# A change to a kernel

A Trainium2 kernel in Tile. Each change is traced through the code before it is run; then its result is given, and at the end why.

## The inputs

The reference program's inputs, by name, type and shape:

~~~text
L0_attn_x: float32 [8, 512, 256]
L0_attn_conv_w: float32 [256, 1, 3]
L0_attn_maa_x: float32 [256]
L0_attn_maa_w: float32 [256]
L0_attn_maa_k: float32 [256]
L0_attn_maa_v: float32 [256]
L0_attn_maa_r: float32 [256]
L0_attn_maa_g: float32 [256]
L0_attn_maa_w1: float32 [256, 160]
L0_attn_maa_w2: float32 [5, 32, 256]
L0_attn_time_decay: float32 [256]
L0_attn_decay_w1: float32 [256, 64]
L0_attn_decay_w2: float32 [64, 256]
L0_attn_Wr: float32 [256, 256]
L0_attn_Wk: float32 [256, 256]
L0_attn_Wv: float32 [256, 256]
L0_attn_Wg: float32 [256, 256]
L0_attn_Wo: float32 [256, 256]
L0_attn_ln_w: float32 [256]
L0_attn_ln_b: float32 [256]
L0_attn_gate_w: float32 [256, 256]
L0_attn_gate_b: float32 [256]
L0_ffn_Wg: float32 [8, 256]
L0_ffn_W1: float32 [8, 704, 256]
L0_ffn_W2: float32 [8, 704, 256]
L0_ffn_W3: float32 [8, 256, 704]
L1_attn_norm1_w: float32 [256]
L1_attn_norm2_w: float32 [256]
L1_attn_g_wq: float32 [256, 256]
L1_attn_g_kv_down: float32 [256, 64]
L1_attn_g_k_up: float32 [64, 64]
L1_attn_g_v_up: float32 [64, 64]
L1_attn_g_wo: float32 [256, 256]
L1_attn_l_wq: float32 [256, 256]
L1_attn_l_wk: float32 [256, 64]
L1_attn_l_wv: float32 [256, 64]
L1_attn_l_wo: float32 [256, 256]
L1_ffn_router_w: float32 [16, 256]
L1_ffn_correction_bias: float32 [16]
L1_ffn_gate_w: float32 [16, 256, 64]
L1_ffn_up_w: float32 [16, 256, 64]
L1_ffn_down_w: float32 [16, 64, 256]
L1_ffn_shared_gate_w: float32 [512, 256]
L1_ffn_shared_up_w: float32 [512, 256]
L1_ffn_shared_down_w: float32 [256, 512]
~~~

## The kernel

This version passes the check below. Parts that the changes do not touch are left out, as marked.

~~~python
from contextlib import ExitStack
import numpy as np
import concourse.bass as bass
import concourse.tile as tile
from concourse import mybir
from concourse._compat import with_exitstack
F32 = mybir.dt.float32
I32 = mybir.dt.int32
AF = mybir.ActivationFunctionType
ALU = mybir.AluOpType
AX = mybir.AxisListType
PSUM = bass.MemoryType.PSUM
DRAM = bass.MemoryType.DRAM
ENG = mybir.EngineType
PINNED = {ENG.PE, ENG.DVE, ENG.Activation, ENG.SP}
P = 128
B, T, D = 8, 512, 256
NC = D // P
NT = T // P
H = 16
HD = 16
PAD = 2
E0, H0 = 8, 704
NJ0 = H0 // P
CH = 256
NS = CH // P
TOP0 = 2
NCH = B * T * TOP0 // CH + E0 - 1
NSLOT = NCH * CH
NTT = B * NT
# ... lines 31 to 38 left out
FMAX = float(np.finfo(np.float32).max)
VECS = (
    "conv0", "conv1", "conv2", "maa_x", "maa_w", "maa_k", "maa_v", "maa_r", "maa_g",
    "time_decay", "ln_w", "ln_b", "gate_b", "norm1_w", "norm2_w",
)
VEC = {n: i for i, n in enumerate(VECS)}
_C = {}
# ... lines 46 to 52 stand in the diff
    _C[_n] = (_at, _at + _w)
    _at += _w
NCONST = _at
FIRST_L1 = _C["tri16"][0]
def constants():
    f = np.float32
    p, q = np.arange(P)[:, None], np.arange(P)[None, :]
    out = np.zeros((P, NCONST), f)
    def put(name, a):
        lo, hi = _C[name]
        out[:, lo:hi] = np.broadcast_to(np.asarray(a, f).reshape(-1, hi - lo), (P, hi - lo))
    put("ident", p == q)
    put("take", np.arange(32 + 24)[None, :] == 24 + p // HD)
    block = (p % 8 == q % 8).astype(f) / HD
    put("mean", block)
    put("center", (p == q).astype(f) - block)
    for name, n in (("tri8", E0), ("tri16", E1), ("tri4", G1)):
        put(name, np.arange(n)[None, :] < np.arange(n)[:, None])
# ... lines 71 to 77 stand in the diff
    put("band", (gap >= 0) & (gap < WIN))
    for s, base in (("g", 1000000.0), ("l", 10000.0)):
        inv = f(1.0) / f(base) ** (np.arange(0, HD, 2, dtype=f) / f(HD))
        ang = np.arange(T, dtype=f)[:, None] * inv[None, :]
        cos = np.repeat(np.cos(ang), 2, axis=1)
        sin = np.stack([-np.sin(ang), np.sin(ang)], axis=-1).reshape(T, HD)
        for name, a in ((f"cos_{s}", cos), (f"sin_{s}", sin)):
            put(name, a.reshape(NT, P, HD).transpose(1, 0, 2).reshape(P, NT * HD))
    return out
def by_value():
    row = np.arange(D)
    c, g, s, hh = row // P, row % P // 32, row % 32 // 8, row % 8
    return c * P + hh * HD + 4 * s + g
def bc(ap, axis, n):
    shape = list(ap.shape)
    shape.insert(axis, n)
    return ap.unsqueeze(axis).to_broadcast(shape)
def tokens(x):
    return x.rearrange("(n p) d -> p n d", p=P)
def then(*gens):
    for gen in gens:
        yield from gen
class Turns:
    def __init__(self):
        self.running = []
    def add(self, *gens):
        self.running += gens
    def turn(self):
        for gen in list(self.running):
            if next(gen, self) is self:
                self.running.remove(gen)
    def finish(self):
        while self.running:
            self.turn()
@with_exitstack
def two_layers(ctx: ExitStack, tc: tile.TileContext, a: dict, out: bass.AP):
    nc = tc.nc
    vec_e, act_e, pool_e, pe = nc.vector, nc.scalar, nc.gpsimd, nc.tensor
    const = ctx.enter_context(tc.tile_pool(name="const", bufs=1))
    stream = ctx.enter_context(tc.tile_pool(name="stream", bufs=1, space=DRAM))
    small = ctx.enter_context(tc.tile_pool(name="small", bufs=2))
    hold = ctx.enter_context(tc.tile_pool(name="hold", bufs=1))
    shares_at = ctx.enter_context(tc.tile_pool(name="shares", bufs=3, space=DRAM))
    def held(i, shape, name):
        return hold.tile(shape, F32, tag=f"held{i}", name=name)
    cst = const.tile([P, FIRST_L1], F32, name="cst")
    act_e.dma_start(cst, a["cst"][:, :FIRST_L1])
    C = {n: cst[:, lo:hi] for n, (lo, hi) in _C.items() if hi <= FIRST_L1}
# ... lines 126 to 135 left out
        C[n] = cstr[:, _C[n][0] - first1 : _C[n][1] - first1]
    def V(name, c):
        return vecs[:, VEC[name], c : c + 1]
    vec_e.tensor_scalar(
        vecs[:, VEC["conv1"], :], vecs[:, VEC["conv1"], :], 1.0, None, ALU.subtract
    )
    after = [stream.tile([T, D], F32, name=f"after{b}", tag=f"after{b}") for b in range(B)]
    outs = stream.tile([NSLOT, D], F32, name="outs")
    slot = [const.tile([P, NTT], I32, name=f"slot{i}", tag=f"slot{i}") for i in range(2)]
    wslot = [const.tile([P, NTT], F32, name=f"wslot{i}", tag=f"wslot{i}") for i in range(2)]
    mhalf = const.tile([P, NT * (H + KVH)], F32, name="mhalf")
    pool_e.memset(mhalf, -0.5)
    geps = const.tile([P, 1], F32, name="geps")
    vec_e.memset(geps, 1e-05 * 8.0**2)
    def rsqrt(o, x, n):
        pool_e.tensor_tensor(o, x, mhalf[:, :n], ALU.pow)
    def layer_norm(dst, src, tag):
        st = small.tile([P, NT, 6], F32, tag="bnst", name=f"bnst_{tag}")
        mv = small.tile([P, NT, 2], F32, tag="bnmv", name=f"bnmv_{tag}")
        for t in range(NT):
            vec_e.bn_stats(st[:, t, :], src[:, t, :])
            vec_e.bn_aggr(mv[:, t, :], st[:, t, :])
# ... lines 158 to 163 stand in the diff
            )
    def chosen(dst, s, n, k, tri, temp, tag):
        rows = s.shape[1]
        gt = temp([P, rows, n, n], f"gt{n}", f"gt{n}_{tag}")
        eq = temp([P, rows, n, n], f"eq{n}", f"eq{n}_{tag}")
        other, own = bc(s, 2, n), bc(s, 3, n)
        vec_e.tensor_tensor(gt, other, own, ALU.is_gt)
        vec_e.tensor_tensor(eq, other, own, ALU.is_equal)
        vec_e.tensor_tensor(
            eq.rearrange("p r i j -> p r (i j)"), eq.rearrange("p r i j -> p r (i j)"),
            bc(tri, 1, rows), ALU.mult,
# ... lines 175 to 177 left out
        vec_e.tensor_scalar(dst, dst, float(k), None, ALU.is_lt)
    def transposed(bank, src, name):
        out = []
        for c in range(NC):
            ps = bank(f"{name}{c}")
# ... lines 183 to 188 left out
    done = set()
    def until(*what):
        while what not in done:
            yield
    own = {}
    place_of = {}
    def entry(b):
        if b >= 3:
            yield from until("out", b - 3)
        bank, temp = place_of["bank"], place_of["temp"]
        acc = held(b % 3, [P, NT, D], f"acc{b}")
        nc.sync.dma_start(acc, tokens(after[b]))
        for half in range(2):
            ys = []
            for t in range(2 * half, 2 * half + 2):
                n = b * NT + t
                for i in range(2):
                    y = temp([P, D], "y0", f"y0_{n}_{i}", 4)
                    pool_e.indirect_dma_start(
                        out=y, out_offset=None, in_=outs,
                        in_offset=bass.IndirectOffsetOnAxis(ap=slot[i][:, n : n + 1], axis=0),
                    )
                    ys.append((t, n, i, y))
            yield
            yield
            for t, n, i, y in ys:
                vec_e.scalar_tensor_tensor(
                    acc[:, t, :], y, wslot[i][:, n : n + 1], acc[:, t, :], ALU.mult, ALU.add
# ... lines 217 to 236 stand in the diff
        pss = transposed(bank, x, f"x_{b}")
        yield
        xT = held(6 + b % 2, [P, NC, T], f"xT_{b}")
        for c in range(NC):
            act_e.copy(xT[:, c, :], pss[c])
        own[b] = acc, x, xT
        done.add(("x", b))
        yield
        ps = bank(f"lg_{b}")
        for t in range(NT):
            for c in range(NC):
                pe.matmul(
                    ps[:, t * E1 : (t + 1) * E1], xT[:, c, t * P : (t + 1) * P], rtw[:, c, :],
# ... lines 250 to 252 left out
        def rt(n, tag):
            return small.tile([P, NT, n], F32, tag=tag, name=f"{tag}_{b}", bufs=1)
        s, sb, sel = rt(E1, "rs"), rt(E1, "rsb"), rt(E1, "rsel")
# ... lines 256 to 282 left out
        ps = bank(f"cT_{b}")
# ... lines 284 to 292 left out
    with ExitStack() as l0:
        l0.enter_context(tc.manual_schedule(engines=PINNED))
        keep = l0.enter_context(tc.tile_pool(name="keep0", bufs=1))
        rw = l0.enter_context(tc.tile_pool(name="rw", bufs=1))
        side = ExitStack()
        ew = side.enter_context(tc.tile_pool(name="ew", bufs=2, side="right"))
        hpool = side.enter_context(tc.tile_pool(name="h0", bufs=4, side="right"))
        ex = side.enter_context(tc.tile_pool(name="ex", bufs=2, side="right"))
        dram = l0.enter_context(tc.tile_pool(name="dram", bufs=2, space=DRAM))
        ps_gu = l0.enter_context(tc.tile_pool(name="ps_gu", bufs=4, space=PSUM))
        ps_rw = l0.enter_context(tc.tile_pool(name="ps_rw", bufs=2, space=PSUM))
        ps_e = l0.enter_context(tc.tile_pool(name="ps_e", bufs=1, space=PSUM))
        ps_s = l0.enter_context(tc.tile_pool(name="ps_s", bufs=1, space=PSUM))
        wmix = keep.tile([P, 6, NC, D], F32, name="wmix")
        act_e.dma_start(wmix, a["wmix"])
        m1w = keep.tile([P, NC, 160], F32, name="m1w")
        act_e.dma_start(m1w, a["maa_w1"])
        m2a = keep.tile([P, D], F32, name="m2a")
        act_e.dma_start(m2a, a["maa_w2"][0:P])
        m2b = keep.tile([96, D], F32, name="m2b")
        act_e.dma_start(m2b[64:, :], a["maa_w2"][P : P + 32])
        dw1 = keep.tile([P, NC, 64], F32, name="dw1")
        act_e.dma_start(dw1, a["decay_w1"])
        dw2 = keep.tile([64, D], F32, name="dw2")
# ... lines 317 to 335 stand in the diff
                ps = ps_gu.tile([P, T], F32, tag="gu", name=f"xt_{b}_{c}")
                for t in range(NT):
                    pe.transpose(
                        ps[:, t * P : (t + 1) * P], xn[:, t, c * P : (c + 1) * P], ident
                    )
                t = rw.tile([P, T], F32, tag="kv", name=f"xT_{b}_{c}", bufs=4)
                act_e.copy(t, ps)
                act_e.dma_start(lines[b][c * P : (c + 1) * P], t)
                xT.append(t)
            yield
            ps = ps_rw.tile([P, T], F32, tag="rw", name=f"sc_{b}")
            for t in range(NT):
                for c in range(NC):
                    pe.matmul(
                        ps[:, t * E0 : (t + 1) * E0], xT[c][:, t * P : (t + 1) * P], wg0[:, c, :],
                        start=c == 0, stop=c == NC - 1,
                    )
            yield
# ... lines 354 to 362 stand in the diff
                return x.rearrange("p t e -> p (t e)")
            n = NTT * E0
            one = tmp([P, P], "one", "gn")
            vec_e.memset(one, 1.0)
# ... lines 367 to 372 stand in the diff
                out=flat(upto), data0=C["fresh"], data1=flat(cnt), initial=0.0,
                op0=ALU.mult, op1=ALU.add,
            )
            nf = T * B // CH
            over = tmp([P, E0, nf], "over", "gn")
            vec_e.tensor_tensor(over, bc(upto[:, :, NTT - 1], 2, nf), bc(C["full"], 1, E0), ALU.is_gt)
            ch, chto = tmp([P, E0], "ch"), tmp([P, E0], "chto")
            vec_e.tensor_reduce(ch, over, AX.X, ALU.add)
            vec_e.tensor_tensor_scan(
# ... lines 382 to 393 stand in the diff
            vec_e.tensor_tensor(upto, upto, bc(chto, 2, NTT), ALU.add)
            pos = tmp([P, NTT, E0], "pos", "gn")
            vec_e.tensor_tensor(
                pos, ps[:, 0, :].rearrange("p (t e) -> p t e", e=E0),
                upto.rearrange("p e t -> p t e"), ALU.add,
            )
            at, low, high = tmp([P, NTT, E0], "at", "gt8"), tmp([P, NTT], "low"), tmp([P, NTT], "high")
            vec_e.tensor_scalar(at, pos, -1.0, float(NSLOT), ALU.mult, ALU.add)
            vec_e.tensor_tensor(at, at, pick0, ALU.mult)
            vec_e.tensor_reduce(low, at, AX.X, ALU.max)
            vec_e.tensor_scalar(low, low, -1.0, float(NSLOT), ALU.mult, ALU.add)
            vec_e.tensor_copy(slot[0], low)
# ... lines 406 to 428 stand in the diff
                out=w, out_offset=None, in_=of,
                in_offset=bass.IndirectOffsetOnAxis(ap=wrow[:, i : i + 1], axis=0),
            )
# ... lines 432 to 440 stand in the diff
            for c in range(NC):
                for n in range(NS):
                    pe.transpose(
                        ps[:, c, n * P : (n + 1) * P], xs[:, n, c * P : (c + 1) * P], ident
                    )
# ... lines 446 to 452 stand in the diff
                wd = weights(i, "wdn", a["w0_dn"], DN0, 1)
                xT = ex.tile([P, NC, CH], F32, tag="xT", name=f"xsT_{i}", bufs=1)
                act_e.copy(xT, xps)
                if i + 1 < NCH:
                    nxt = weights(i + 1, "wgu", a["w0_gu"], GU0, 2)
                    xs = load_slots(i + 1)
                yield
                def hidden(o, at):
                    for c in range(NC):
                        pe.matmul(
                            o, w[:, at + c * P : at + (c + 1) * P], xT[:, c, :],
                            start=c == 0, stop=c == NC - 1,
                        )
                hs = [hpool.tile([P, 2, CH], F32, tag="h", name=f"h_{i}_{j}") for j in range(3)]
                def product(j, g, u):
                    n = 2 - j // 2
                    vec_e.tensor_tensor(hs[j][:, :n, :], hs[j][:, :n, :], u[:, :n, :], ALU.mult)
                    if n == 1:
                        o = hs[j][64:, 1, :]
                        vec_e.tensor_tensor(o, o, g[64:, 1, :], ALU.mult)
                last = None
                for j in range(3):
                    g = ps_gu.tile([P, 2, CH], F32, tag="gu", name=f"g_{i}_{j}")
# ... lines 476 to 480 left out
                    u = ps_gu.tile([P, 2, CH], F32, tag="gu", name=f"u_{i}_{j}")
# ... lines 482 to 487 left out
                    last = g, u
                    yield
                if i + 1 < NCH:
                    ps = turned(i + 1, xs)
                product(2, *last)
                yield
                y = ps_gu.tile([P, NS, D], F32, tag="gu", name=f"y_{i}")
                for n in range(NS):
                    for j in range(NJ0 + 1):
                        lo = 64 * (j == NJ0)
                        pe.matmul(
                            y[:, n, :], hs[j // 2][lo:, j % 2, n * P : (n + 1) * P],
                            wd[lo:, j * D : (j + 1) * D], start=j == 0, stop=j == NJ0,
                        )
                        if j % 3 == 2:
                            yield
                ys = ex.tile([P, NS, D], F32, tag="ys", name=f"ys_{i}", bufs=1)
                act_e.copy(ys, y)
                pool_e.dma_start(
                    outs[i * CH : (i + 1) * CH].rearrange("(n p) d -> p n d", p=P), ys
# ... lines 508 to 529 stand in the diff
                        ps, wmix[:, w, c, co * P : (co + 1) * P], xs[c],
# ... lines 531 to 580 stand in the diff
                            pe.matmul(ps, m2a[rows, cols], t5a[rows, :], start=True, stop=True)
                        else:
                            pe.matmul(ps, m2b[64:, cols], t5b, start=True, stop=True)
# ... lines 584 to 667 stand in the diff
            kv = rw.tile([P, NV, T], F32, tag="kv", name=f"kv{c}{vg}_{b}", bufs=4)
# ... lines 669 to 675 stand in the diff
            todo = [(b, c, vg) for b in range(B) for c in range(NC) for vg in range(STEPS)]
            kvs = {todo[0]: spread(*todo[0])}
            late = []
            for n, (b, c, vg) in enumerate(todo):
                if c == vg == 0:
# ... lines 681 to 688 stand in the diff
                if len(late) == 2:
                    for sums in late:
                        sums()
# ... lines 692 to 698 stand in the diff
                    vec_e.tensor_tensor_scan(
                        out=kv[:, i, :], data0=qc, data1=kv[:, i, :], initial=0.0,
                        op0=ALU.mult, op1=ALU.add,
                    )
                    vec_e.tensor_tensor_scan(
                        out=kv[:, i, ::-1], data0=dc[:, ::-1], data1=kv[:, i, ::-1],
# ... lines 705 to 707 left out
                vec_e.tensor_tensor(kv, kv, bc(rc, 1, NV), ALU.mult)
                def sums(b=b, c=c, vg=vg, kv=kv, y=y, z=z, x=x):
                    for i in range(NV):
                        r0, at = (vg * NV + i) % 4 * 32, (vg * NV + i) // 4
                        pe.matmul(
                            y[r0 : r0 + 32, :], C["take"][:, 24 - 8 * at : 56 - 8 * at],
                            kv[:, i, :], start=at == 0, stop=at == 3, skip_group_check=True,
                        )
                    if vg == STEPS - 1:
                        turns.add(ending(b, c, y, z, x))
                late.append(sums)
                yield
# ... lines 720 to 726 stand in the diff
            vec_e.tensor_tensor(yg, sig[:, c, :], y, ALU.mult)
            yield
            yc = ps_e.tile([P, T], F32, tag="e", name=f"yc{c}_{b}")
            pe.matmul(yc, C["center"], yg, start=True, stop=True)
            yield
            sq = rw.tile([P, T], F32, tag="gn", name=f"sq{c}_{b}", bufs=2)
            act_e.activation(sq, yc, AF.Square)
            zc = z[:, c, :]
            act_e.copy(zc, yc)
            yield
            var = ps_rw.tile([P, NT, 8], F32, tag="rw", name=f"var{c}_{b}")
            for t in range(NT):
                pe.matmul(
                    var[:, t, :], sq[:, t * P : (t + 1) * P], C["mean"][:, :8],
# ... lines 741 to 743 left out
            sd = rw.tile([P, NT, 8], F32, tag="sd", name=f"sd{c}_{b}")
            act_e.activation(sd, var, AF.Sqrt, bias=geps)
# ... lines 746 to 751 left out
            rs = ps_rw.tile([P, T], F32, tag="rw", name=f"rs{c}_{b}")
# ... lines 753 to 758 left out
            pool_e.tensor_tensor(zc, zc, g[:, c, :], ALU.mult)
# ... lines 760 to 762 left out
            made.pop(b)
            yield
            for t in range(0, NT, 2):
                ps = ps_e.tile([P, 2, D], F32, tag="e", name=f"o{t}_{b}")
# ... lines 767 to 771 left out
                        )
                yield
                vec_e.tensor_tensor(x[:, t : t + 2, :], x[:, t : t + 2, :], ps, ALU.add)
            yield
            yield
            nc.sync.dma_start(tokens(after[b]), x)
# ... lines 778 to 798 stand in the diff
            yield
            act_e.dma_start(cstr, a["cst"][:, first1:last1])
            act_e.dma_start(rtw, a["router_w"])
            act_e.dma_start(cbias, a["correction_bias"].to_broadcast([P, E1]))
            tag_of = {
                "y0": ("xf", 4), "gt4": ("t5a", 1), "eq4": ("th", 1), "gt16": ("dx", 1),
                "eq16": ("xnT", 1), "cT": ("xf", 4),
            }
            place_of["bank"] = lambda name: ps_gu.tile([P, T], F32, tag="gu", name=name)
            place_of["temp"] = lambda shape, tag, name, bufs=1: rw.tile(
                shape, F32, tag=tag_of[tag][0], name=name, bufs=tag_of[tag][1]
            )
            turns.add(entry(0))
            for _ in range(6):
                yield
            for name, of, shape in (
                ("gq", "g_wq", [P, NC, D]), ("go", "g_wo", [P, NC, D]),
                ("lqkv", "l_wqkv", [P, NC, D + P]),
            ):
                W[name] = pool.tile(shape, F32, name=name)
                act_e.dma_start(W[name], a[of])
                yield
            for j in range(NF1):
                w1.append(pool.tile([P, 3, D], F32, name=f"w1_{j}", tag=f"w1_{j}"))
                act_e.dma_start(w1[j], a["w1"][j])
                yield
        W, w1 = {}, []
# ... lines 826 to 832 stand in the diff
        turns.finish()
    with ExitStack() as l1:
        l1.enter_context(tc.manual_schedule(engines=PINNED))
        keep = l1.enter_context(tc.tile_pool(name="keep1", bufs=1))
        at = l1.enter_context(tc.tile_pool(name="at", bufs=1))
        ps_w = l1.enter_context(tc.tile_pool(name="ps_w", bufs=3, space=PSUM))
        ps_sc = l1.enter_context(tc.tile_pool(name="ps_sc", bufs=4, space=PSUM))
        ps_o = l1.enter_context(tc.tile_pool(name="ps_o", bufs=1, space=PSUM))
        cst1 = keep.tile([P, NCONST - last1], F32, name="cst1")
        act_e.dma_start(cst1, a["cst"][:, last1:])
        for n, (lo, hi) in _C.items():
            if lo >= last1:
                C[n] = cst1[:, lo - last1 : hi - last1]
        gq, go, lqkv = W["gq"], W["go"], W["lqkv"]
        gdown = keep.tile([P, NC, 64], F32, name="gdown")
        act_e.dma_start(gdown, a["g_kv_down"])
        gup = keep.tile([64, P], F32, name="gup")
# ... lines 850 to 854 left out
        def bank(name):
            return ps_w.tile([P, T], F32, tag="w", name=name)
        place_of["bank"] = bank
        place_of["temp"] = lambda shape, tag, name, bufs=1: at.tile(
            shape, F32, tag={"gt4": "gt16", "eq4": "eq16"}.get(tag, tag), name=name, bufs=bufs
        )
        def rms_scale(sq, name):
            rs = at.tile([P, NT], F32, tag=f"rms{name[0]}", name=f"rms_{name}", bufs=3)
# ... lines 863 to 879 left out
        def heads_of(n):
# ... lines 881 to 884 left out
            xg = at.tile([P, NC, T], F32, tag="xg", name=f"xg_{name}")
            if window:
# ... lines 887 to 890 left out
                pss = transposed(bank, x, f"xl_{b}")
# ... lines 892 to 894 left out
                rs = rms_scale(sq, name)
                yield
            else:
                yield from until("x", b)
                x, xT = own[b][1:3]
# ... lines 900 to 904 left out
                rs = rms_scale(sq, name)
# ... lines 906 to 920 left out
            last = []
            for t in range(NT + 2):
# ... lines 923 to 934 left out
                if t % 2 == 0 and t:
# ... lines 936 to 944 left out
                    last = last[2:]
# ... lines 946 to 986 left out
            pss = transposed(bank, qn, f"qT_{name}")
            yield
            out = []
            for i in range(3):
# ... lines 991 to 997 left out
                if i < 2:
                    pss = transposed(bank, kpad[:, :, i, :], f"kT{i}_{name}")
# ... lines 1000 to 1066 left out
        def divided(n, c, odd, att, o):
# ... lines 1068 to 1088 left out
            pss = transposed(bank, att, f"attT_{name}")
# ... lines 1090 to 1176 left out
        turns = Turns()
# ... lines 1178 to 1181 left out
        for _ in attentions(turns):
# ... lines 1183 to 1191 left out
    def experts(gate, up, down):
        def cut(w, lo, hi):
            return w[:, lo:hi].reshape(E0, hi - lo, NC, P).transpose(0, 3, 2, 1)
        parts = []
        for j in range(NJ0):
            for w in (gate, up):
                parts.append(cut(w, j * P, (j + 1) * P).reshape(E0, P, D))
        half = [cut(w, NJ0 * P, H0) for w in (gate, up)]
        parts.append(np.concatenate(half, axis=3).reshape(E0, P, D))
        d = np.zeros((E0, NJ0 + 1, P, D), np.float32)
        dT = down.transpose(0, 2, 1)
        d[:, :NJ0] = dT[:, : NJ0 * P].reshape(E0, NJ0, P, D)
        d[:, NJ0, 64:] = dT[:, NJ0 * P :]
        dn = d.transpose(0, 2, 1, 3).reshape(E0 * P, DN0)
        return np.concatenate(parts, axis=2).reshape(E0 * P, GU0), dn
# ... lines 1207 to 1219 left out
    gu, dn = experts(f0["W1"], f0["W2"], f0["W3"])
# ... lines 1221 to 1268 left out
~~~

## The check

Each version is built for the chip and then run in the instruction-level simulator with its race detector on. The run must end, and the outputs must be finite and agree with the reference within bounds. A version can fail by a data race, a semaphore race, a deadlock, NaN or inf, wrong values, a read of memory that it has not written, or a refusal by the build. The simulator fills memory that was never written with NaN and refuses most reads of bytes that still belong to an earlier tile. Tile gives a tile its slot at its first write; tiles of one tag take their slots in the order in which the code first writes them, while other ready work may be reordered; a deadlock over slots is found when the kernel is built.

## Change 1, to the kernel above

~~~diff
--- before.py
+++ after.py
@@ -46,7 +46,7 @@
 _at = 0
 for _n, _w in (
     ("ident", P), ("take", 32 + 24), ("mean", P), ("center", P), ("tri8", E0 * E0),
-    ("before", P), ("fresh", E0 * NTT), ("full", T * B // CH), ("chunk", NCH), ("part", 1),
+    ("before", P), ("fresh", E0 * NTT), ("full", T * B // CH), ("count", P), ("part", 1),
     ("tri16", E1 * E1), ("tri4", G1 * G1), ("causal", P), ("band", P + WIN),
     ("cos_g", NT * HD), ("sin_g", NT * HD), ("cos_l", NT * HD), ("sin_l", NT * HD),
 ):
@@ -71,7 +71,7 @@
     put("before", p < q)
     put("fresh", np.arange(E0 * NTT)[None, :] % NTT != 0)
     put("full", np.arange(T * B // CH)[None, :] * CH)
-    put("chunk", np.arange(NCH)[None, :])
+    put("count", np.arange(P)[None, :])
     put("part", p)
     put("causal", p <= q)
     gap = np.arange(P + WIN)[None, :] - p
@@ -158,6 +158,7 @@
         rs = small.tile([P, NT], F32, tag="bnrs", name=f"bnrs_{tag}")
         vec_e.tensor_scalar(rs, mv[:, :, 1], 1e-05, None, ALU.add)
         rsqrt(rs, rs, NT)
+        yield
         for t in range(NT):
             vec_e.tensor_scalar(
                 dst[:, t, :], src[:, t, :], mv[:, t, 0:1], rs[:, t : t + 1], ALU.subtract, ALU.mult
@@ -217,20 +218,7 @@
                 )
         yield
         x = held(3 + b % 3, [P, NT, D], f"x1_{b}")
-        st = small.tile([P, NT, 6], F32, tag="bnst", name=f"bnst_b{b}")
-        mv = small.tile([P, NT, 2], F32, tag="bnmv", name=f"bnmv_b{b}")
-        for t in range(NT):
-            vec_e.bn_stats(st[:, t, :], acc[:, t, :])
-            vec_e.bn_aggr(mv[:, t, :], st[:, t, :])
-        rs = small.tile([P, NT], F32, tag="bnrs", name=f"bnrs_b{b}")
-        vec_e.tensor_scalar(rs, mv[:, :, 1], 1e-05, None, ALU.add)
-        rsqrt(rs, rs, NT)
-        yield
-        for t in range(NT):
-            vec_e.tensor_scalar(
-                x[:, t, :], acc[:, t, :], mv[:, t, 0:1], rs[:, t : t + 1],
-                ALU.subtract, ALU.mult,
-            )
+        yield from layer_norm(x, acc, f"b{b}")
         yield
         if b >= 2:
             yield from until("ffn", b - 2)
@@ -317,19 +305,15 @@
         act_e.dma_start(dw2, a["decay_w2"])
         routes = rw.tile([P, 2, NTT, E0], F32, tag="z", name="routes")
         score, pick0 = routes[:, 0], routes[:, 1]
-        slots = dram.tile([NSLOT, D], F32, name="slots", bufs=1)
+        normed = dram.tile([B * T, D], F32, name="normed", bufs=1)
         lines = [dram.tile([D, T], F32, name=f"xnT{b}", tag=f"xnT{b}", bufs=1) for b in range(B)]
         xns = [held(b, [P, NT, D], f"xn{b}") for b in range(B)]
-        def clear_slots():
-            zero = rw.tile([P, D], F32, tag="t5a", name="zero")
-            vec_e.memset(zero, 0.0)
-            n = NSLOT // P
-            nc.sync.dma_start(slots.rearrange("(p n) d -> p n d", p=P), bc(zero, 1, n))
         def temp0(shape, tag, name, bufs=1):
             return rw.tile(shape, F32, tag=tag, name=name, bufs=bufs)
         def norm_and_route(b):
             xn = xns[b]
-            layer_norm(xn, xn, f"a{b}")
+            yield from layer_norm(xn, xn, f"a{b}")
+            nc.sync.dma_start(tokens(normed[b * T : (b + 1) * T]), xn)
             yield
             xT = []
             for c in range(NC):
@@ -354,9 +338,14 @@
             s = score[:, b * NT : (b + 1) * NT, :]
             vec_e.tensor_copy(s.rearrange("p n e -> p (n e)"), ps[:, : NT * E0])
             chosen(pick0[:, b * NT : (b + 1) * NT, :], s, E0, TOP0, C["tri8"], temp0, f"a{b}")
+            routed.append(b)
             yield
         wrow = keep.tile([P, NCH], I32, name="wrow")
+        whose = keep.tile([P, NCH * NS], I32, name="whose")
+        routed = []
         def place():
+            while len(routed) < B:
+                yield
             def tmp(shape, name, tag=None):
                 return rw.tile(shape, F32, tag=tag or name, name=name, bufs=2 if tag == "gn" else 1)
             def flat(x):
@@ -367,6 +356,7 @@
             ps = ps_gu.tile([P, 2, n], F32, tag="gu", name="ranks")
             pe.matmul(ps[:, 0, :], C["before"], flat(pick0), start=True, stop=True)
             pe.matmul(ps[:, 1, :], one, flat(pick0), start=True, stop=True)
+            yield
             cnt, upto = tmp([P, E0, NTT], "cnt", "gt8"), tmp([P, E0, NTT], "upto", "eq8")
             vec_e.tensor_copy(cnt, ps[:, 1, :].rearrange("p (t e) -> p e t", e=E0))
             vec_e.tensor_tensor_scan(
@@ -382,12 +372,13 @@
                 out=chto, data0=one[:, :E0], data1=ch, initial=0.0, op0=ALU.mult, op1=ALU.add
             )
             past = tmp([P, NCH, E0], "past", "x")
-            vec_e.tensor_tensor(past, bc(C["chunk"], 2, E0), bc(chto, 1, NCH), ALU.is_ge)
+            vec_e.tensor_tensor(past, bc(C["count"][:, :NCH], 2, E0), bc(chto, 1, NCH), ALU.is_ge)
             own = tmp([P, NCH], "own")
             vec_e.tensor_reduce(own, past, AX.X, ALU.add)
             vec_e.tensor_scalar(own, own, float(E0 - 1), float(P), ALU.min, ALU.mult)
             vec_e.tensor_scalar(own, own, C["part"], None, ALU.add)
             vec_e.tensor_copy(wrow, own)
+            yield
             vec_e.tensor_tensor(chto, chto, ch, ALU.subtract)
             vec_e.tensor_scalar(chto, chto, float(CH), None, ALU.mult)
             vec_e.tensor_tensor(upto, upto, cnt, ALU.subtract)
@@ -406,23 +397,59 @@
             vec_e.tensor_tensor(at, pos, pick0, ALU.mult)
             vec_e.tensor_reduce(high, at, AX.X, ALU.max)
             vec_e.tensor_copy(slot[1], high)
+            yield
             vec_e.tensor_tensor(at, pos, bc(high, 2, E0), ALU.is_equal)
             vec_e.tensor_tensor(at, at, pick0, ALU.mult)
             vec_e.tensor_tensor(pos, pick0, at, ALU.subtract)
             for w, of in zip(wslot, (pos, at)):
                 vec_e.tensor_tensor(of, of, score, ALU.mult)
                 vec_e.tensor_reduce(w, of, AX.X, ALU.add)
-        def scatter():
-            for n in range(NTT):
-                for i in range(2):
-                    put = pool_e.indirect_dma_start(
-                        out=slots,
-                        out_offset=bass.IndirectOffsetOnAxis(ap=slot[i][:, n : n + 1], axis=0),
-                        in_=xns[n // NT][:, n % NT, :], in_offset=None,
-                    )
-                    tc.declare_no_dep(put.ins, group="scatter", query=mybir.DependencyQuery.ANY_SYNC, reason="slots are disjoint")
-                    tc.add_to_no_dep_group("scatter", put.ins)
-                yield
+        def turn_round():
+            n2 = NCH * NS
+            parts = rw.tile([P, 5, NTT], F32, tag="x", name="parts")
+            low, high, number = parts[:, 0:2], parts[:, 2:4], parts[:, 4]
+            low, high = [[w[:, i] for i in range(2)] for w in (low, high)]
+            whole = rw.tile([P, NTT], I32, tag="th", name="whole")
+            for i in range(2):
+                vec_e.tensor_scalar(whole, slot[i], P - 1, None, ALU.bitwise_and)
+                vec_e.tensor_copy(low[i], whole)
+                vec_e.tensor_scalar(whole, slot[i], 7, None, ALU.arith_shift_right)
+                vec_e.tensor_copy(high[i], whole)
+            vec_e.tensor_scalar(
+                number, C["count"][:, :NTT], float(P), C["part"], ALU.mult, ALU.add
+            )
+            yield
+            inv = ps_e.tile([P, n2], F32, tag="e", name="inv")
+            last = None
+            for k in range(NTT // 4 + 1):
+                if last:
+                    for j in range(4):
+                        for i in range(2):
+                            pe.matmul(
+                                inv, last[0][:, i, j, :], last[1][:, i, j, :],
+                                start=k == 1 and i + j == 0,
+                                stop=k == NTT // 4 and (i, j) == (1, 3),
+                            )
+                    last = None
+                if k < NTT // 4:
+                    ls = held(k % 4, [P, 2, 4, P], f"ls{k}")
+                    hs = held(4 + k % 4, [P, 2, 4, n2], f"hs{k}")
+                    for i in range(2):
+                        for o, of in ((ls, low), (hs, high)):
+                            n = o.shape[3]
+                            vec_e.tensor_tensor(
+                                o[:, i], bc(of[i][:, 4 * k : 4 * k + 4], 2, n),
+                                bc(C["count"][:, :n], 1, 4), ALU.is_equal,
+                            )
+                    for j in range(4):
+                        n = 4 * k + j
+                        act_e.activation(
+                            hs[:, :, j, :], hs[:, :, j, :], AF.Copy, scale=number[:, n : n + 1]
+                        )
+                    last = ls, hs
+                yield
+            vec_e.tensor_copy(whose, inv)
+            yield
         def weights(i, name, of, n, bufs):
             w = ew.tile([P, n], F32, tag=name, name=f"{name}_{i}", bufs=bufs)
             pool_e.indirect_dma_start(
@@ -432,9 +459,12 @@
             return w
         def load_slots(i):
             xs = ex.tile([P, NS, D], F32, tag="xs", name=f"xs_{i}", bufs=2)
-            pool_e.dma_start(
-                xs, slots[i * CH : (i + 1) * CH].rearrange("(n p) d -> p n d", p=P)
-            )
+            for n in range(NS):
+                at = i * NS + n
+                pool_e.indirect_dma_start(
+                    out=xs[:, n, :], out_offset=None, in_=normed,
+                    in_offset=bass.IndirectOffsetOnAxis(ap=whose[:, at : at + 1], axis=0),
+                )
             return xs
         def turned(i, xs):
             ps = ps_gu.tile([P, NC, CH], F32, tag="gu", name=f"xsT_{i}")
@@ -446,7 +476,10 @@
             return ps
         def experts():
             nxt = weights(0, "wgu", a["w0_gu"], GU0, 2)
-            ps = turned(0, load_slots(0))
+            xs = load_slots(0)
+            for _ in range(3):
+                yield
+            ps = turned(0, xs)
             yield
             for i in range(NCH):
                 w, xps = nxt, ps
@@ -508,22 +541,19 @@
                 )
         made = {}
         def projections(b):
-            xnT = rw.tile([P, NC, T + 2 * PAD], F32, tag="xnT", name=f"xnT_{b}")
-            pool_e.memset(xnT[:, :, 0:PAD], 0.0)
-            pool_e.memset(xnT[:, :, PAD + T :], 0.0)
-            nc.sync.dma_start(
-                xnT[:, :, PAD : PAD + T], lines[b].rearrange("(c p) t -> p c t", p=P)
-            )
-            xT = [xnT[:, c, PAD : PAD + T] for c in range(NC)]
-            for _ in range(3):
-                yield
-            def shifted(c, s):
-                return xnT[:, c, PAD + s : PAD + s + T]
+            first = b == 0
+            made[b] = {}
             def big(tag, bufs=2):
                 return rw.tile([P, NC, T], F32, tag=tag, name=f"{tag}_{b}", bufs=bufs)
             def bank(name):
                 return ps_rw.tile([P, T], F32, tag="rw", name=f"{name}_{b}")
-            def project(w, xs, co, name):
+            def other_bank(name):
+                return ps_gu.tile([P, T], F32, tag="gu", name=f"{name}_{b}") if first else bank(name)
+            def mix(name, i, other=False):
+                if other and first:
+                    return held(i, [P, T], f"{name}_{b}")
+                return rw.tile([P, T], F32, tag="xf", name=f"{name}_{b}", bufs=4)
+            def project(w, xs, co, name, bank=bank):
                 ps = bank(name)
                 for c in range(NC):
                     pe.matmul(
@@ -531,50 +561,27 @@
                         start=c == 0, stop=c == NC - 1,
                     )
                 return ps
+            def projected(xs, w, name, bank=bank):
+                pss = []
+                for co in range(NC):
+                    pss.append(project(w, xs, co, f"{name}{co}", bank))
+                    yield
+                return big(name), pss
+            xnT = rw.tile([P, NC, T + 2 * PAD], F32, tag="xnT", name=f"xnT_{b}")
+            xT = [xnT[:, c, PAD : PAD + T] for c in range(NC)]
             dx = big("dx", 1)
-            for c in range(NC):
-                o = dx[:, c, :]
-                vec_e.tensor_scalar(o, xT[c], V("conv1", c), None, ALU.mult)
-                vec_e.scalar_tensor_tensor(o, shifted(c, -1), V("conv0", c), o, ALU.mult, ALU.add)
-                vec_e.scalar_tensor_tensor(o, shifted(c, 1), V("conv2", c), o, ALU.mult, ALU.add)
-                yield
             dxs = [dx[:, c, :] for c in range(NC)]
-            sig = big("sig")
-            pss = []
-            for co in range(NC):
-                pss.append(project(5, dxs, co, f"gate{co}"))
-                yield
-            for co in range(NC):
-                act_e.activation(sig[:, co, :], pss[co], AF.Sigmoid, bias=V("gate_b", co))
-            xxx = []
-            for c in range(NC):
-                t = rw.tile([P, T], F32, tag="xf", name=f"xxx{c}_{b}", bufs=4)
-                vec_e.scalar_tensor_tensor(t, dxs[c], V("maa_x", c), xT[c], ALU.mult, ALU.add)
-                xxx.append(t)
             t5a = rw.tile([P, T], F32, tag="t5a", name=f"t5a_{b}")
             th = rw.tile([96, T], F32, tag="th", name=f"th_{b}")
             t5b = th[64:, :]
-            yield
-            both = ((t5a, 0, 0, P), (t5b, P, 64, 96))
-            pss = []
-            for _, lo, r0, r1 in both:
-                ps = bank(f"t5{lo}")
-                for c in range(NC):
-                    pe.matmul(
-                        ps[r0:r1, :], m1w[:, c, lo : lo + r1 - r0], xxx[c],
-                        start=c == 0, stop=c == NC - 1,
-                    )
-                pss.append(ps)
-                yield
-            for (t5, _, r0, r1), ps in zip(both, pss):
-                act_e.activation(t5, ps[r0:r1, :], AF.Tanh)
-            yield
-            def mixed(*fs):
+            def shifted(c, s):
+                return xnT[:, c, PAD + s : PAD + s + T]
+            def mixed(*fs, other=False):
                 xs = {f: [] for f in fs}
                 for c in range(NC):
                     pss = []
                     for f in fs:
-                        ps = bank(f"m{f}{c}")
+                        ps = (other_bank if other else bank)(f"m{f}{c}")
                         cols = slice(c * P, (c + 1) * P)
                         if f < 4:
                             rows = slice(32 * f, 32 * f + 32)
@@ -584,84 +591,125 @@
                         pss.append(ps)
                     yield
                     for f, ps in zip(fs, pss):
-                        t = rw.tile([P, T], F32, tag="xf", name=f"xf{f}{c}_{b}", bufs=4)
+                        t = mix(f"xf{f}{c}", 2 * c + (f != fs[0]), other)
                         vec_e.scalar_tensor_tensor(
                             t, ps, V("maa_" + "wkvrg"[f], c), dxs[c], ALU.add, ALU.mult
                         )
-                        (vec_e if b < 2 else pool_e).tensor_tensor(t, t, xT[c], ALU.add)
+                        pool_e.tensor_tensor(t, t, xT[c], ALU.add)
                         xs[f].append(t)
                 yield
                 yield
                 return [xs[f] for f in fs]
-            def projected(xs, w, name):
+            def inputs():
+                pool_e.memset(xnT[:, :, 0:PAD], 0.0)
+                pool_e.memset(xnT[:, :, PAD + T :], 0.0)
+                nc.sync.dma_start(
+                    xnT[:, :, PAD : PAD + T], lines[b].rearrange("(c p) t -> p c t", p=P)
+                )
+                for _ in range(3):
+                    yield
+                for c in range(NC):
+                    o = dx[:, c, :]
+                    vec_e.tensor_scalar(o, xT[c], V("conv1", c), None, ALU.mult)
+                    for s, n in ((-1, "conv0"), (1, "conv2")):
+                        vec_e.scalar_tensor_tensor(o, shifted(c, s), V(n, c), o, ALU.mult, ALU.add)
+                    yield
+                xxx = []
+                for c in range(NC):
+                    t = mix(f"xxx{c}", c)
+                    vec_e.scalar_tensor_tensor(t, dxs[c], V("maa_x", c), xT[c], ALU.mult, ALU.add)
+                    xxx.append(t)
+                yield
+                both = ((t5a, 0, 0, P), (t5b, P, 64, 96))
+                pss = []
+                for _, lo, r0, r1 in both:
+                    ps = bank(f"t5{lo}")
+                    for c in range(NC):
+                        pe.matmul(
+                            ps[r0:r1, :], m1w[:, c, lo : lo + r1 - r0], xxx[c],
+                            start=c == 0, stop=c == NC - 1,
+                        )
+                    pss.append(ps)
+                    yield
+                for (t5, _, r0, r1), ps in zip(both, pss):
+                    act_e.activation(t5, ps[r0:r1, :], AF.Tanh)
+                yield
+                done.add(("inputs", b))
+            def values():
+                yield from until("inputs", b)
+                sig, pss = yield from projected(dxs, 5, "sig")
+                for co in range(NC):
+                    act_e.activation(sig[:, co, :], pss[co], AF.Sigmoid, bias=V("gate_b", co))
+                xv, xk = yield from mixed(2, 1)
+                v, pss = yield from projected(xv, 2, "v")
+                for co in range(NC):
+                    act_e.copy(v[:, co, :], pss[co])
+                vd = dram.tile([D, T], F32, tag="vd", name=f"vd_{b}")
+                act_e.dma_start(vd.rearrange("(c p) t -> p c t", p=P), v)
+                yield
+                k, pss = yield from projected(xk, 1, "k")
+                for co in range(NC):
+                    act_e.mul(k[:, co, :], pss[co], -1.0)
+                made[b].update(vd=vd, sig=sig, k=k)
+                done.add(("keys", b))
+                yield
+            def decays():
+                yield from until("inputs", b)
+                d = rw.tile([P, NC, T + 1], F32, tag="d", name=f"d_{b}", bufs=2)
+                vec_e.memset(d[:, :, T:], 0.0)
+                dT = d[:, :, :T]
+                xw, xr = yield from mixed(0, 3, other=True)
+                ps = other_bank("dw")
+                for c in range(NC):
+                    pe.matmul(ps[:64, :], dw1[:, c, :], xw[c], start=c == 0, stop=c == NC - 1)
+                yield
+                act_e.activation(th[:64, :], ps[:64, :], AF.Tanh)
+                r, pss = yield from projected(xr, 0, "r", other_bank)
+                for co in range(NC):
+                    act_e.copy(r[:, co, :], pss[co])
                 pss = []
                 for co in range(NC):
-                    pss.append(project(w, xs, co, f"{name}{co}"))
-                    yield
-                return big(name), pss
-            xv, xk = yield from mixed(2, 1)
-            v, pss = yield from projected(xv, 2, "v")
-            for co in range(NC):
-                act_e.copy(v[:, co, :], pss[co])
-            vd = dram.tile([D, T], F32, tag="vd", name=f"vd_{b}")
-            act_e.dma_start(vd.rearrange("(c p) t -> p c t", p=P), v)
-            yield
-            k, pss = yield from projected(xk, 1, "k")
-            for co in range(NC):
-                act_e.mul(k[:, co, :], pss[co], -1.0)
-            yield
-            d = rw.tile([P, NC, T + 1], F32, tag="d", name=f"d_{b}", bufs=2)
-            vec_e.memset(d[:, :, T:], 0.0)
-            dT = d[:, :, :T]
-            xw, xr = yield from mixed(0, 3)
-            ps = bank("dw")
-            for c in range(NC):
-                pe.matmul(ps[:64, :], dw1[:, c, :], xw[c], start=c == 0, stop=c == NC - 1)
-            yield
-            act_e.activation(th[:64, :], ps[:64, :], AF.Tanh)
-            r, pss = yield from projected(xr, 0, "r")
-            for co in range(NC):
-                act_e.copy(r[:, co, :], pss[co])
-            pss = []
-            for co in range(NC):
-                pss.append(bank(f"w{co}"))
-                pe.matmul(
-                    pss[co], dw2[:, co * P : (co + 1) * P], th[:64, :], start=True, stop=True
-                )
-            yield
-            for co in range(NC):
-                act_e.activation(dT[:, co, :], pss[co], AF.Exp, bias=V("time_decay", co))
-            act_e.activation(dT, dT, AF.Exp, scale=-1.0)
-            yield
-            q = rw.tile([P, NC, T + 1], F32, tag="v", name=f"q_{b}", bufs=2)
-            vec_e.tensor_scalar(q, d, 1.0, -1e-12, ALU.subtract, ALU.min)
-            vec_e.scalar_tensor_tensor(q, d, 1.0, q, ALU.add, ALU.mult)
-            yield
-            near = [
-                rw.tile([P, T], F32, tag="xf", name=f"near{c}_{b}", bufs=4) for c in range(NC)
-            ]
-            for c in range(NC):
-                act_e.activation(near[c], q[:, c, :T], AF.Ln, scale=-1.0)
-            for c in range(NC):
-                act_e.activation(near[c], near[c], AF.Exp, scale=-1.0)
-            yield
-            dq = big("dq")
-            for c in range(NC):
-                vec_e.tensor_tensor(dq[:, c, :], q[:, c, :T], near[c], ALU.mult)
-                vec_e.scalar_tensor_tensor(
-                    dq[:, c, :], dq[:, c, :], 2.0, near[c], ALU.add, ALU.mult
-                )
-            yield
-            vec_e.scalar_tensor_tensor(dq, dq, -1.0, q[:, :, 1:], ALU.mult, ALU.mult)
-            vec_e.tensor_tensor(dq, dq, dT, ALU.mult)
-            yield
-            vec_e.tensor_tensor(k, k, q[:, :, 1:], ALU.mult)
-            yield
-            (xg,) = yield from mixed(4)
-            g, pss = yield from projected(xg, 3, "g")
-            for co in range(NC):
-                act_e.activation(g[:, co, :], pss[co], AF.Silu)
-            made[b] = vd, sig, k, d, dq, r, g
+                    pss.append(other_bank(f"w{co}"))
+                    pe.matmul(
+                        pss[co], dw2[:, co * P : (co + 1) * P], th[:64, :], start=True, stop=True
+                    )
+                yield
+                for co in range(NC):
+                    act_e.activation(dT[:, co, :], pss[co], AF.Exp, bias=V("time_decay", co))
+                act_e.activation(dT, dT, AF.Exp, scale=-1.0)
+                yield
+                q = rw.tile([P, NC, T + 1], F32, tag="v", name=f"q_{b}", bufs=2)
+                vec_e.tensor_scalar(q, d, 1.0, -1e-12, ALU.subtract, ALU.min)
+                vec_e.scalar_tensor_tensor(q, d, 1.0, q, ALU.add, ALU.mult)
+                yield
+                near = [mix(f"near{c}", 4 + c, True) for c in range(NC)]
+                for c in range(NC):
+                    act_e.activation(near[c], q[:, c, :T], AF.Ln, scale=-1.0)
+                for c in range(NC):
+                    act_e.activation(near[c], near[c], AF.Exp, scale=-1.0)
+                yield
+                dq = big("dq")
+                for c in range(NC):
+                    vec_e.tensor_tensor(dq[:, c, :], q[:, c, :T], near[c], ALU.mult)
+                    vec_e.scalar_tensor_tensor(
+                        dq[:, c, :], dq[:, c, :], 2.0, near[c], ALU.add, ALU.mult
+                    )
+                yield
+                vec_e.scalar_tensor_tensor(dq, dq, -1.0, q[:, :, 1:], ALU.mult, ALU.mult)
+                vec_e.tensor_tensor(dq, dq, dT, ALU.mult)
+                yield
+                yield from until("keys", b)
+                k = made[b]["k"]
+                vec_e.tensor_tensor(k, k, q[:, :, 1:], ALU.mult)
+                made[b].update(d=d, dq=dq, r=r)
+                done.add(("scans", b))
+                yield
+                (xg,) = yield from mixed(4)
+                g, pss = yield from projected(xg, 3, "g")
+                for co in range(NC):
+                    act_e.activation(g[:, co, :], pss[co], AF.Silu)
+                made[b]["g"] = g
+            return inputs(), values(), decays()
         NV = 2
         STEPS = P // (P // HD) // NV
         def spread(b, c, vg):
@@ -669,7 +717,7 @@
             for hh in range(P // HD):
                 row = c * P + hh * HD + vg * NV
                 nc.sync.dma_start(
-                    kv[hh * HD : (hh + 1) * HD], bc(made[b][0][row : row + NV, :], 0, HD)
+                    kv[hh * HD : (hh + 1) * HD], bc(made[b]["vd"][row : row + NV, :], 0, HD)
                 )
             return kv
         def scans(turns):
@@ -681,8 +729,8 @@
                     x = rw.tile([P, NT, D], F32, tag="x", name=f"x_{b}")
                     z = rw.tile([P, NC, T], F32, tag="z", name=f"z_{b}")
                     if b + 1 < B:
-                        turns.add(projections(b + 1))
-                _, _, k, d, dq, r, _ = made[b]
+                        turns.add(then(*projections(b + 1)))
+                k, d, dq, r = (made[b][n] for n in ("k", "d", "dq", "r"))
                 dc, qc, kc, rc = d[:, c, 1:], dq[:, c, :], k[:, c, :], r[:, c, :]
                 kv = kvs.pop((b, c, vg))
                 vec_e.tensor_tensor(kv, kv, bc(kc, 1, NV), ALU.mult)
@@ -692,7 +740,7 @@
                     late = []
                 if vg == 0:
                     y = ps_s.tile([P, T], F32, tag="ys", name=f"ys{c}_{b}")
-                if n + 1 < len(todo) and (todo[n + 1][0] in made):
+                if n + 1 < len(todo) and ("keys", todo[n + 1][0]) in done:
                     kvs[todo[n + 1]] = spread(*todo[n + 1])
                 yield
                 for i in range(NV):
@@ -720,7 +768,7 @@
             for sums in late:
                 sums()
         def ending(b, c, y, z, x):
-            _, sig, _, _, _, _, g = made[b]
+            sig, g = made[b]["sig"], made[b]["g"]
             if c == 0:
                 nc.sync.dma_start(x, tokens(a["x"][b]))
             yg = rw.tile([P, T], F32, tag="gn", name=f"yg{c}_{b}", bufs=2)
@@ -778,21 +826,15 @@
         for b in range(B):
             nc.sync.dma_start(xns[b], tokens(a["x"][b]))
         turns = Turns()
-        first = projections(0)
+        start, values, decays = projections(0)
+        beside = [start, values, decays]
         for b in range(B):
             turns.add(norm_and_route(b))
+            if 1 <= b < 7:
+                turns.add(beside[{1: 0, 2: 2, 3: 1, 4: 2, 5: 1, 6: 2}[b]])
             turns.turn()
-            if b == 1:
-                turns.add(first)
-                turns.turn()
-                clear_slots()
-            elif b in (2,3):
-                turns.add(first)
+        while ("scans", 0) not in done:
             turns.turn()
-        for _ in range(3):
-            turns.turn()
-        place()
-        turns.finish()
         def begin():
             side.close()
             pool = ctx.enter_context(tc.tile_pool(name="w1", bufs=1, side="right"))
@@ -826,7 +868,7 @@
         def last():
             turns.add(begin())
             yield
-        slot_work = then(scatter(), experts(), last())
+        slot_work = then(place(), turn_round(), experts(), last())
         turns.add(slot_work)
         for _ in scans(turns):
             turns.turn()
~~~

### Trace

1. The hunks in order.
 - Constants: `chunk` (NCH columns) becomes `count` (P columns).
 - `layer_norm` becomes a generator with a `yield` after `rsqrt`, and `entry` now uses it through `yield from`.
 - DRAM `slots` and `clear_slots` go, and `normed` [4096, 256] arrives. `norm_and_route` writes `normed` and appends to `routed`.
 - `place` becomes a generator.
 - `scatter` gives way to `turn_round` (tags x, th, held0 to held7, and `inv` in ps_e), which makes `whose`.
 - `load_slots` becomes two gathers from `normed`. `experts` waits three turns before its first transpose.
 - `projections` splits into `inputs`, `values` and `decays`, with `made[b]` a dict and `done` marks.
 - `scans` and `ending` read the dict.
 - The opening loop runs one turn per batch and adds `beside` entries. `slot_work` gains `place()` and `turn_round()`.

2. `count` sizes. NCH = 8·512·2/256 + 7 = 39, NS = 2, n2 = 78, NTT = 32. The slices `[:, :39]`, `[:, :32]`, `[:, :78]` and `[:, :128]` all fit in 128 columns. `past` gets the same values 0..38 as before.

3. `turn_round` arithmetic. A slot is 128·high + low and is below 9984, so high ≤ 77. `ls` marks low and `hs` marks high, scaled by `number` = 128·n + p. The result `inv[low, high]` is the token row in `normed`, which `tokens(normed[b*T:(b+1)*T])` writes as b·512 + t·128 + p. `load_slots` uses column `i * NS + n` for slot i·256 + n·128 + p, which is the same high. A slot without a token gets 0 and fetches row 0, which is finite and in bounds; no token's slot index refers to that result.

4. The `inv` accumulation. Start is set at k == 1 with i = j = 0. Stop is set at k == 8, i = 1, j = 3. That is 8·8 = 64 matmuls into 78·4 = 312 bytes, one bank. The start flag clears the bank's bits once for the group, as the PSUM page of the Trainium skill describes, and the rest add. At k = 0 `last` is None, so no matmul is issued. This part closes.

5. Could the shared tag `th` lock up? `whole` is written in the fourth segment of `slot_work`: ranks, wrow, slots, then wslot and the start of `turn_round`. `th_1` is written by the Tanh in the ninth segment of `inputs(1)`: three waits, two dx, xxx, two t5, then tanh. The last read of `th_0` is in `mixed(4)`, by the second turn of the scans. The order is `th_0` reads, `whole`, `th_1`, with no cycle.

6. Generators held more than once. `decays` is added at b = 2, 4 and 6, and `values` at 3 and 5. `turn` walks a copy of the list, and each exhausted entry returns `self` and removes one occurrence, so the counts agree.

7. The opening loop by hand, since it now makes one turn per batch where the old one made at least two. Old order: `layer_norm(xn, xn, ...)` ran whole, then `yield`. The second turn of b = 0 ran the transposes and `act_e.dma_start(lines[b][c * P : (c + 1) * P], t)`. `first` was first added at b = 1, after `lines[0]` was written.

8. New order, b = 0: running is [norm0]. norm0 runs `bn_stats`, `rsqrt` and stops at the new `yield` inside `layer_norm`.
 b = 1: running is [norm0, norm1, start], because `{1: 0, ...}[1]` selects `beside[0]`. norm0 resumes, normalises, issues `nc.sync.dma_start(tokens(normed[...]), xn)` and stops at the next `yield`. norm1 reaches its inner `yield`. Then `start` runs its first segment.

9. What does that first segment hold? `inputs()` has the two pool memsets of the pads and then, before any `yield`, `nc.sync.dma_start(xnT[:, :, PAD : PAD + T], lines[b].rearrange(...))` with b = 0. Its three waits come after this DMA, not before it.

10. Is there an earlier writer of `lines[0]`? Its only printed writer is the `act_e.dma_start` in the third segment of `norm_and_route(0)`, which runs in the turn of b = 2. No `until` stands before the load, and `done` carries no mark for `lines`. `lines[0]` is a fresh DRAM tile with its own tag `xnT0`, so nothing else fills it. The read comes first in code order, so dependency tracking sees no prior write to wait on and would at most hold the later write behind this read. The order of the generators within the turn does not help, since norm0 already went first and still stopped one segment short.

11. Later batches: `inputs(1)` is issued once the scans begin, many turns after norm1 wrote `lines[1]`. Only batch 0 is hit.

12. The other moved reads. `made[0]["vd"]` is set before `("keys", 0)`, and `decays` waits on that mark before `("scans", 0)`, so the first `spread` has its source. `whose` is written before `load_slots(0)`, since `then` runs `turn_round` to its end first. The `xnT_1` memset is traced ahead of the last pool reads of `xnT_0`, but Pool is not in `PINNED`, and the SP queue has already issued the second `spread`, so the remaining work of batch 0 does not wait on it. Lines 705 to 707 are left out, so the exact number of turns per scan step is not settled here.

13. Weighing. The load of `lines[0]` one turn before its write is certain on every schedule, because code order sets it. It is met near the very start, before any computation on `xnT_0`. The bytes read were never written; NaN in `dx` would be the consequence if the read itself were let through. A refusal by the build to read a tile without a slot is a smaller possibility. The forecast is a failure by a read of unwritten memory.

Verdict before the run: it reads memory that it has not written, or goes out of bounds (chance of passing: 4 in 100).

### Result

The version deadlocked.

~~~text
DeadlockException: Deadlock detected!
Tile xnT_1_726 (needed by I-756, InstMemset from kernel.py::604) is waiting for a slot of tag 'xnT' of pool 'rw' (bufs=1); all of that tag's slots are held by xnT_0_166.
Tile sc_5_514 (needed by I-515, InstMatmult from kernel.py::333) is waiting for a slot of tag 'rw' of pool 'ps_rw' (bufs=2); all of that tag's slots are held by t50_0_447, t5128_0_502.
If the tiles on a line above must be live at the same time, raise bufs= for their tag or give some of them another tag.
  line 1307, in kernel: with tile.TileContext(nc) as tc:
~~~

## Trying a fix

The second line is the cycle: matmul I-515 needs a `ps_rw` slot for `sc_5`, and both belong to `t50_0` and `t5128_0`. With one turn per batch, t50_0 falls in turn 7 (from 0), t5128_0 and then sc_5 in turn 8, both Tanh in turn 9. After sc_5, turn 8 traces batch 6's transposes and their `act_e.copy`. PE and Activation are pinned: those copies wait behind I-515, the Tanh that frees t50_0 behind the copies. The memset I-756 for `xnT_1` only waits for `xnT_0`'s stalled readers. The change dropped the loop's second turn. Steps 8 to 10 name another effect: `lines[0]` is loaded in turn 1, written in turn 2. Restoring that turn mends both spacings; more `rw` banks would leave the unwritten read.

~~~diff
--- before.py
+++ after.py
@@ -834,4 +834,5 @@
                 turns.add(beside[{1: 0, 2: 2, 3: 1, 4: 2, 5: 1, 6: 2}[b]])
             turns.turn()
+            turns.turn()
         while ("scans", 0) not in done:
             turns.turn()
~~~

With two turns, `lines[0]` is written in turn 2 by norm0, ahead of `start`. t50_0 falls in turn 8, t5128_0 and sc_3 in turn 9; the Tanh in turn 10 precedes batch 4's copies, so PE gets its bank. The new risk is that `values` now meets sc_4 to sc_7 in the two banks; recounted, each wait ends at a Vector or Activation read not behind the blocked matmul. Left-out lines and first-time code in `turn_round` remain the main doubt. Chance of passing: 80 in 100.

The patched version passed the check.

The run confirms that one restored `turns.turn()` passes the check; neither spacing was tested alone, and the patched version was not run on a chip. The patch cures the fault and gives up the one-turn-per-batch opening. Retagging `sc_{b}` could mend at most the slots. "`values` now meets sc_4 to sc_7" is false: `values` ends in turn 16, and sc_7, in turn 17, meets `mixed(4)` and `g`.

## Why change 1 failed

PE and Activation are in `PINNED`, so each keeps code order, and a slot must not wait for a read behind work that needs the waiting write; the code gives the order, and the message the held slots. In the kernel above `first` was listed three times, so no `sc` tile was written between `t50` and Tanh. For the second fault: a load traced before its source's write has nothing to wait for.

On a chip. The build stops while the instructions are being ordered, so no program exists and nothing reaches a chip.

The trace in hindsight. No step visited `ps = ps_rw.tile([P, T], F32, tag="rw", name=f"sc_{b}")` beside `bank(f"t5{lo}")`. Step 7 saw the schedule thin to one turn per batch, and steps 8 to 10 followed that only as far as `lines[0]`. Running the same table on to turns 7, 8 and 9 would have shown two held slots, a third claimant, and the copies of `norm_and_route(6)` ahead of Tanh. Step 5 tested tag `th` for a cycle and left the two-slot PSUM tag untested.

Step 12 has the order of `xnT` wrong. In the first turn of the scans the three `decays` entries stand ahead of `inputs(1)` in the list and trace both Pool reads of `xnT_0` in `mixed(4)`, so the memset of `xnT_1` is traced after them.

Step 13 ranked the read as met first; ordering for the build comes before any simulated read.

The second fault of steps 9 and 10 stands on the printed lines, but its outcome was not run. The patched version does not have it: `start` still enters at b = 1, but by then `norm_and_route(0)` has run two segments, and it stands ahead of `start` in the list, so it writes `lines[0]` earlier in the same turn as the load.

To carry over. When a change alters how many segments of interleaved generators run per turn on pinned engines, tabulate, for each tag they share, in PSUM or SBUF, the turn of each first write and of the read that frees it, and their order within a turn. Then check whether the freeing instruction stands behind work that its own engine can only do after the waiting write.
